# A change to a kernel

A Trainium2 kernel in raw Bass. Each change is traced through the code before it is run; then its result is given, and at the end why.

## The inputs

From the reference program:

~~~python
kernel_name = 'mk_adaln_ffn_d1_seqx_r4_d3d012'
_drawn_inputs = setup_inputs
def setup_inputs(seed: int=0):
    np.random.seed(seed)
    _w = jnp.asarray
    def _rec_inputs():
        import jax
        import jax.numpy as jnp
        _rk = jax.random.key(seed)
        x = -1.394e-06 + 0.9999 * jax.random.normal(jax.random.fold_in(_rk, 1), (4, 512, 512), jnp.float32)
        _lenS = 512 - jax.random.randint(jax.random.fold_in(_rk, 7), (4,), 0, max(1, 512 // 4) + 1, jnp.int32)
        _lenS2 = 512 - jax.random.randint(jax.random.fold_in(_rk, 8), (4,), 0, max(1, 512 // 4) + 1, jnp.int32)
        cond_2048 = -0.00499425 + 1.0058 * jax.random.normal(jax.random.fold_in(_rk, 11), (4, 512), jnp.float32)
        return (x, cond_2048)
    x, cond_2048 = _rec_inputs()
    def _L0_cond_setup():
        import jax, jax.numpy as jnp
        import numpy as np
        B, T, D = (16, 128, 512)
        key = jax.random.key(seed)
        k0, k1, k2, k3 = jax.random.split(key, 4)
        scale = 1.0 / np.sqrt(D)
        return {'initial_state': jax.random.normal(k0, (B, D), jnp.float32), 'inputs': jax.random.normal(k1, (B, T, D), jnp.float32), 'W_ih': jax.random.normal(k2, (D, 3 * D), jnp.float32) * scale, 'W_hh': jax.random.normal(k3, (D, 3 * D), jnp.float32) * scale, 'b_ih': jnp.zeros((3 * D,), jnp.float32), 'b_hh': jnp.zeros((3 * D,), jnp.float32)}
    _L0_cond_all = _L0_cond_setup()
    _L0_cond_in = {k: v for k, v in _L0_cond_all.items() if k in ('W_ih', 'W_hh', 'b_ih', 'b_hh')}
    del _L0_cond_all
    def _L0_ffn_setup():
        import jax, jax.numpy as jnp
        import numpy as np
        B, T, D, E, H = (4, 512, 512, 4, 2048)
        TOPK = 2
        CAPACITY_FACTOR = 1
        key = jax.random.key(seed)
        k0, k1, k2, k3 = jax.random.split(key, 4)
        x = jax.random.normal(k0, (B, T, D), dtype=jnp.float32)
        Wg = jax.random.normal(k1, (D, E), dtype=jnp.float32) * 0.02
        bg = jnp.zeros((E,), dtype=jnp.float32)
        W1 = jax.random.normal(k2, (E, D, H), dtype=jnp.float32) * (1.0 / np.sqrt(D))
        W2 = jax.random.normal(k3, (E, H, D), dtype=jnp.float32) * (1.0 / np.sqrt(H))
        return {'x': x, 'Wg': Wg, 'bg': bg, 'W1': W1, 'W2': W2}
    _L0_ffn_all = _L0_ffn_setup()
    _L0_ffn_in = {k: v for k, v in _L0_ffn_all.items() if k in ('Wg', 'bg', 'W1', 'W2')}
    del _L0_ffn_all
    return {'x': x, 'cond_2048': cond_2048, 'L0_cond_W_ih': _L0_cond_in['W_ih'], 'L0_cond_W_hh': _L0_cond_in['W_hh'], 'L0_cond_b_ih': _L0_cond_in['b_ih'], 'L0_cond_b_hh': _L0_cond_in['b_hh'], 'L0_ffn_Wg': _L0_ffn_in['Wg'], 'L0_ffn_bg': _L0_ffn_in['bg'], 'L0_ffn_W1': _L0_ffn_in['W1'], 'L0_ffn_W2': _L0_ffn_in['W2']}
def setup_inputs(seed=0):
    import zlib
    import numpy as np
    out = dict(_drawn_inputs(seed))
    spreads = {'L0_cond_b_ih': (0.0, 0.1), 'L0_cond_b_hh': (0.0, 0.1), 'L0_ffn_bg': (0.0, 0.1)}
    factors = {'cond_2048': 3.948}
    for name, (base, spread) in spreads.items():
        noise = np.random.default_rng([zlib.crc32(name.encode()), seed]).standard_normal(out[name].shape)
        drawn = base * np.exp(spread * noise) if base else spread * noise
        out[name] = jnp.asarray(drawn.astype(out[name].dtype))
    for name, factor in factors.items():
        out[name] = (out[name] * factor).astype(out[name].dtype)
    return out
~~~

## The kernel

This version passes the check below. Parts that the changes do not touch are left out, as marked.

~~~python
from contextlib import ExitStack
import numpy as np
import concourse.bass as bass
from concourse import mybir
ALU = mybir.AluOpType
ACT = mybir.ActivationFunctionType
AX = mybir.AxisListType
RMAX = bass.bass_isa.ReduceOp.max
F32 = mybir.dt.float32
F16 = mybir.dt.float16
BF16 = mybir.dt.bfloat16
I32 = mybir.dt.int32
P = 128
SEG = 16
BURN = 8
ROUGH = 20
FILLED = 24
# ... lines 18 to 24 stand in the diff
    NB, T, D = x.shape
    N = NB * T
    E, _, H = w1.shape
    CAP = N // E
    L = T // SEG
    COLS = NB * SEG
    KD = D // P
    KH = H // P
    NT = N // P
    NG = CAP // P
    ROW = D + E
    GCOLS = 512
# ... lines 37 to 42 stand in the diff
            return ctx.enter_context(nc.sbuf_tensor(name, shape, dt))
        def sem(name):
            return ctx.enter_context(nc.semaphore(name))
        ps = ctx.enter_context(nc.psum_tensor("ps", [P, 8, 512], F32))
# ... lines 47 to 50 left out
        gi = big[:, :].rearrange("p (n j g c) -> p n j g c", n=NC_, j=KD, g=3)
        CHUNK_GI = 3 * KD * GCOLS
        gi_rz = big[:, :].bitcast(F16).rearrange("p (n j q) -> p n j q", n=NC_, j=KD)[:, :, :, 0:4 * GCOLS].rearrange(
# ... lines 54 to 71 left out
        CHUNKS, CHUNK = 4, WM // 4
        whh_parts = wa[:, 0:KD * 3 * D].bitcast(F16).rearrange("p (k i m) -> p k i m", k=KD, i=2)
# ... lines 74 to 89 left out
        rz = gru_tmp(2 * KD * COLS).rearrange("p (j g c) -> p j g c", j=KD, g=2)
# ... lines 91 to 100 left out
        diag = sb("diag", [P, 2, P], BF16)
# ... lines 102 to 108 left out
        before = sb("before", [P, P], BF16)
        same = sb("same", [P, P], BF16)
        first_step = sb("first_step", [P, P], BF16)
        bih = sb("bih", [P, 12])
        bhh = sb("bhh", [P, 12])
        bsum = sb("bsum", [P, 12])
# ... lines 115 to 128 stand in the diff
        un_y = sb("un_y", [P, 1])
        un_gates = sb("un_gates", [P, 1])
        gates_scale = sb("gates_scale", [P, 1])
# ... lines 132 to 154 left out
        idx_out = sb("idx_out", [P, NG], I32)
        p_out = sb("p_out", [P, NG])
# ... lines 157 to 165 stand in the diff
            gathered tok_turned tokT_ready ffn1_mm hid_ready ffn2_mm y_ready scattered latched w_peak w_peak_all w_scaled w_high w_low prep hid_made hid_high y_scaled tok_high
            tables sp_waited pool_waited dve_waited pe_waited act_waited pool_consts""".split()
        S = {name: sem(name) for name in names}
# ... lines 169 to 171 left out
        S["x_loaded"] = [sem(f"x_loaded_{n}") for n in range(NC_)]
# ... lines 173 to 175 left out
        w_src = {W1: w1.rearrange("e (c p) h -> e p c h", p=P),
                 W2: w2.rearrange("e (c k p) d -> e p c k d", p=P, c=CHUNKS)}
        rows_dst = hs_rows.rearrange("(c n v) d -> v c n d", v=2, c=COLS)
        ROWS_B = 4
        HIGH, LOW = 0, 1
# ... lines 181 to 206 stand in the diff
            return KD * (i - ROUGH)
        MADE_ROUND, STEPS_ROUND = KD * (L + 1), KD * L
        FIRST = BURN + L
        MADE_F, LOWS_F, STEPS_F = made(FIRST), lows(FIRST), KD * FIRST
        @block.sync
        def _(sp):
            sp.dma_start(x_first, x_t[:, CHUNK_ORDER[0], :, :]).then_inc(S["x_loaded"][0], 16)
# ... lines 214 to 216 left out
            sp.dma_start(xT[:, 1, :, :], x_t[:, CHUNK_ORDER[1], :, :]).then_inc(S["x_loaded"][1], 16)
            for k in range(KD):
                sp.dma_start(whh_sb[:, k, :], whh_src[:, k, :]).then_inc(S["whh_loaded"][k], 16)
            for n in range(2, NC_):
                sp.dma_start(xT[:, n, :, :], x_t[:, CHUNK_ORDER[n], :, :]).then_inc(S["x_loaded"][n], 16)
            sp.wait_ge(S["x_loaded"][NC_ - 1], 16)
            sp.dma_start(out.rearrange("b t d -> (b t) d"), x.rearrange("b t d -> (b t) d")).then_inc(S["out_init"], 16)
            sp.wait_ge(S["gru_over"], 1)
            def load(which, e, fetched):
                for c in range(CHUNKS):
# ... lines 227 to 230 left out
                    src = w_src[which][bass.ds(e, 1), :, c]
                    if which == W1:
                        src = src.rearrange("o p h -> (o p) h")
                    else:
                        src = src.rearrange("o p k d -> (o p) k d")
                        dst = dst.rearrange("p (k d) -> p k d", d=D)
                    sp.dma_start(dst, src).then_inc(S["stage_loaded"][c], 16)
# ... lines 238 to 245 left out
            with sp.Fori(1, E) as e:
                load(W1, e, 2 * e)
                load(W2, e, 2 * e + 1)
            sp.wait_ge(S["out_init"], 16)
            sp.wait_ge(S["rows_stored"], 32 * (NT // ROWS_B))
            sp.wait_ge(S["scattered"], 16 * NG * E)
# ... lines 252 to 261 stand in the diff
                if m % 4 == 0:
                    pe.wait_ge(S["wih_loaded"][m // 4], 16)
                for k in range(KD):
                    mm = pe.matmul(ps[:, 4 + m % 4, :], wih_sb[:, k, m * P:(m + 1) * P], x_first[:, k, :],
                                   start=(k == 0), stop=(k == KD - 1))
                mm.then_inc(S["gi_mm"], 1)
            def fill(first, last):
                for n in range(first, last):
                    q = n // GI_MMS
                    tile, left = 12 + n // (KD * 3), n % (KD * 3)
                    k, product = divmod(left, 3)
                    w, t = PRODUCTS[product]
                    m = TILES[tile][1]
                    if left == 0:
                        if n % GI_MMS == 0:
                            pe.wait_ge(S["wih_split"], KD)
                            pe.wait_ge(S["x_split"], KD * (q + 1))
                        bank_free(tile)
                    mm = pe.matmul(ps[:, 4 + tile % 4, :], wih_parts[:, w, k, m * P:(m + 1) * P],
# ... lines 281 to 342 stand in the diff
                gates_rough(i % 2, i)
            pe.wait_ge(S["whh_ready"], WHH_PIECES)
            for i in range(ROUGH, FIRST + L):
                if i < FILLED:
                    fill(FILL_STEP * i, FILL_STEP * i + FILL_STEP)
                if i == ROUGH:
                    pe.wait_ge(S["gi_low"], 8 * 3)
# ... lines 350 to 357 stand in the diff
                        for u in range(2):
                            done = KD * STEPS_C * c + 4 * u
                            gates(u, c, bass.ds(2 * COLS * i + u * COLS, COLS), base + 8 * i + done,
                                  low_base + 8 * i + done, steps + 8 * i + done)
            def any_apart(count):
                pe.wait_ge(S["worst_ready"], count)
                pe.matmul(ps[0:1, 4, 0:1], worst[:, 2:3], ones[:, 0:1], start=True, stop=True).then_inc(S["worst_mm"], 1)
            any_apart(1)
            pe.wait_ge(S["flag_ready"], 1)
            pe.sem_inc(S["pe_waited"], 1)
            more = pe.value_load(flag[0:1, 0:1])
            with pe.If(more > 0):
                with pe.Fori(0, SEG - 1) as r:
                    pe.wait_ge(S["flag_ready"], r + 1)
                    pe.sem_inc(S["pe_waited"], 1)
# ... lines 373 to 381 left out
            for n in range(NT):
# ... lines 383 to 385 left out
                for k in range(KD):
                    mm = pe.matmul(turn_ps[:, n % 4, k // 2, k % 2, :], states_of(n, k), turn[:, k, :], start=True, stop=True)
                mm.then_inc(S["turned"], 1)
            with pe.Fori(0, SEARCH_PASSES) as i:
                pe.wait_ge(S["above_ready"], i + 1)
                for n in range(NT):
                    mm = pe.matmul(ps[:, 6, 0:E * NCAND], onesb[:, :], above[:, n, :, :].rearrange("p e c -> p (e c)"),
                                   start=(n == 0), stop=(n == NT - 1))
                mm.then_inc(S["total_mm"], 1)
            def earlier_count(bank, maskp, more):
# ... lines 396 to 401 left out
                mm = pe.matmul(o, first_step[:, :], maskp[:, :, NT:2 * NT], start=False, stop=not more)
                if more:
                    for n in range(NT):
                        mm = pe.matmul(o, onesb[:, :], gt[:, :, n:n + 1].to_broadcast([P, E, NT]), start=False,
# ... lines 406 to 411 left out
            def token_list(e):
                for n in range(NT):
                    pe.wait_ge(S["slots_ready"], NT * e + n + 1)
                    for g in range(NG):
                        mm = pe.matmul(ps[:, 6, g:g + 1], slots[:, n, g * P:(g + 1) * P], tok_id[:, n:n + 1],
                                       start=(n == 0 and g == 0), stop=(n == NT - 1), skip_group_check=True)
                mm.then_inc(S["list_mm"], 1)
            def turn_tokens(e):
                pe.wait_ge(S["gathered"], 16 * NG * e + 16 * NG)
                for g in range(NG):
                    for k in range(KD):
                        mm = pe.transpose(ps[:, 4 + g, k * P:(k + 1) * P], tokrow[:, g, k * P:(k + 1) * P],
                                          ident[:, :])
                    mm.then_inc(S["tok_turned"], 1)
            def expert(e, last):
                pe.wait_ge(S["tokT_ready"], NG * e + NG)
                pe.wait_ge(S["w_low"], 4 * CHUNKS * e + 2 * CHUNKS)
                for m in range(KH):
                    if m >= 2:
                        pe.wait_ge(S["hid_made"], KH * e + m - 1)
                    for k in range(KD):
                        for n, (w, t) in enumerate(PRODUCTS):
                            mm = pe.matmul(ps[:, m % 2, :], w1p[:, w, k, m * P:(m + 1) * P], tokT[:, t, k, :],
# ... lines 435 to 439 left out
                for g in range(NG):
                    if g >= 2:
                        pe.wait_ge(S["y_ready"], NG * e + g - 1)
                    for k in range(KH):
                        if g == 0:
                            pe.wait_ge(S["hid_ready"], KH * e + k + 1)
                        for n, (w, h) in enumerate(PRODUCTS):
                            mm = pe.matmul(ps[:, 2 + g % 2, :], hid[:, h, k, g * P:(g + 1) * P], w2p[:, w, k, :],
# ... lines 448 to 457 left out
        def _(act):
# ... lines 459 to 464 left out
            act.activation(worst[:, 3:4], ones[:, 0:1], ACT.Sigmoid).then_inc(S["tables"], 1)
            act.wait_ge(S["tables"], 1)
            act.wait_ge(S["bias_ready"], 1)
            def wih_high(k):
                act.activation(wih_parts[:, HIGH, k, :], wih_sb[:, k, :], ACT.Copy,
                               scale=scale[:, WIH:WIH + 1]).then_inc(S["wih_high"], 1)
            def whh_high(k):
                act.activation(whh_parts[:, k, HIGH, :], whh_sb[:, k, :], ACT.Copy,
                               scale=scale[:, WHH:WHH + 1]).then_inc(S["whh_high"], 1)
            def x_high(q, k):
# ... lines 475 to 500 stand in the diff
            wih_high(0)
            wih_high(1)
            first_tile(4)
            wih_high(2)
# ... lines 505 to 509 left out
            act.wait_ge(S["gates_known"], 1)
            whh_high(0)
            first_tile(7)
            whh_high(1)
            whh_high(2)
            first_tile(8)
# ... lines 516 to 548 stand in the diff
                    continue
                for t in range(12 + 3 * i // 2, 12 + 3 * (i + 1) // 2):
                    tile(t)
                if i % STEPS_C < KD and i < 2 * STEPS_C:
# ... lines 553 to 558 left out
            act.sem_inc(S["act_waited"], 1)
            more = act.value_load(flag[0:1, 0:1])
            with act.If(more > 0):
                with act.Fori(0, SEG - 1) as r:
                    act.wait_ge(S["flag_ready"], r + 1)
                    act.sem_inc(S["act_waited"], 1)
# ... lines 565 to 584 left out
            def hidden(e):
                for m in range(KH):
# ... lines 587 to 589 left out
                    act.activation(hid_full[:, m % HID_RING, :], ps[:, m % 2, :], ACT.Gelu,
                                   scale=un_hid_in[:, 0:1]).then_inc(S["hid_made"], 1)
                    act.wait_ge(S["hid_made"], KH * e + m + 1)
                    act.activation(hid[:, HIGH, m, :], hid_full[:, m % HID_RING, :], ACT.Copy,
                                   scale=hid_scale[:, 0:1]).then_inc(S["hid_high"], 1)
# ... lines 595 to 606 left out
        def _(pool):
# ... lines 608 to 619 left out
            pool.affine_select(out=columns[0:COLS], in_=columns[0:COLS], compare_op=ALU.is_ge, fill=1.0, base=0,
                               pattern=[[0, 2], [-1, COLS]], channel_multiplier=1).then_inc(S["consts_pool"], 1)
# ... lines 622 to 631 left out
            pool.memset(earlier[:, :, :], 0.0).then_inc(S["pool_consts"], 1)
            pool.wait_ge(S["pool_consts"], 6)
# ... lines 634 to 640 stand in the diff
            pool.partition_all_reduce(peak_all[:, X1:X1 + 1], peak[:, X1:X1 + 1], P, RMAX).then_inc(S["peak_known"], 1)
            pool.wait_ge(S["consts_dve"], 1)
# ... lines 643 to 649 stand in the diff
                def low_part(j):
                    pool.wait_ge(S["state_done"], base + (j + 1 - KD * (ROUGH - 1)))
# ... lines 652 to 662 stand in the diff
                    return lambda j: halves[:, i % 2, j, HIGH, :]
                if i < FIRST:
# ... lines 665 to 675 left out
            pool.sem_inc(S["pool_waited"], 1)
# ... lines 677 to 721 left out
        def _(dve):
# ... lines 723 to 727 left out
            dve.memset(halves[:, 0, :, :, :], 0.0).then_inc(S["high_ready"], KD)
            dve.sem_inc(S["rn_done"], KD)
# ... lines 730 to 734 left out
            dve.wait_ge(S["steps_made"], 1)
            dve.wait_ge(S["small_loaded"], 16 * 5)
# ... lines 737 to 742 stand in the diff
                ins.then_inc(S["chain"], 1)
                dve.wait_ge(S["chain"], link_n[0])
            def pow2(cols):
                link(dve.tensor_scalar(peak_all[:, cols], peak_all[:, cols], 1e-30, None, ALU.max))
# ... lines 747 to 753 left out
            dve.tensor_reduce(chunk_peak[:, 3:4], x_first, AX.XY, ALU.max, apply_absolute_value=True
                              ).then_inc(S["chain"], 1)
            for g in range(3):
                dve.wait_ge(S["wih_loaded"][g], 16)
                dve.tensor_reduce(chunk_peak[:, g:g + 1], wih_sb[:, :, g * D:(g + 1) * D], AX.XY, ALU.max,
                                  apply_absolute_value=True).then_inc(S["chain"], 1)
# ... lines 760 to 765 left out
            link(dve.tensor_reduce(peak[:, X0:X0 + 1], xT[:, 1, :, :], AX.XY, ALU.max, apply_absolute_value=True))
            dve.tensor_tensor(peak[:, X0:X0 + 1], peak[:, X0:X0 + 1], chunk_peak[:, 3:4], ALU.max)
            link(dve.tensor_reduce(peak[:, WIH:WIH + 1], chunk_peak[:, 0:3], AX.X, ALU.max))
# ... lines 769 to 785 stand in the diff
                dve.wait_ge(S["wih_high"], k + 1)
                dve.scalar_tensor_tensor(wih_parts[:, LOW, k, :], wih_sb[:, k, :], scale[:, WIH:WIH + 1],
                                         wih_parts[:, HIGH, k, :], ALU.mult, ALU.subtract).then_inc(S["wih_split"], 1)
            def x_low(qk):
# ... lines 790 to 796 stand in the diff
                ins = dve.tensor_reduce(chunk_peak[:, k:k + 1], whh_sb[:, k, :], AX.X, ALU.max, apply_absolute_value=True)
                if k < KD - 1:
# ... lines 799 to 804 left out
            dve.sem_inc(S["peak_ready"], 1)
            wih_low(KD - 1)
            rz_low(6)
            dve.wait_ge(S["peak_known"], 2)
# ... lines 809 to 814 left out
            dve.sem_inc(S["gates_known"], 1)
            for k in range(KD):
                x_low((0, k))
            rz_low(7)
            for n in range(2, NC_):
                dve.wait_ge(S["x_loaded"][n], 16)
            link(dve.tensor_reduce(peak[:, X1:X1 + 1], hx[:, 2 * KD * GCOLS:KD * N], AX.X, ALU.max,
# ... lines 822 to 828 stand in the diff
            for q in range(2):
                ins = dve.tensor_scalar(diag[:, q, :], ident[:, :], un_gi[:, q:q + 1], 1.0 / GI_TO, ALU.mult, ALU.mult)
            link(ins)
            dve.sem_inc(S["diag_ready"], 1)
            dve.sem_inc(S["gi_known"], 1)
            def whh_low(n):
                k, g = divmod(n, 3)
                cols = slice(g * D, (g + 1) * D)
                dve.wait_ge(S["whh_high"], k + 1)
                dve.scalar_tensor_tensor(whh_parts[:, k, LOW, cols], whh_sb[:, k, cols], scale[:, WHH:WHH + 1],
                                         whh_parts[:, k, HIGH, cols], ALU.mult, ALU.subtract).then_inc(S["whh_ready"], 1)
            def step(gi_n, after, src, base, low, moved=False, between=()):
                dst = 1 - src
                if moved:
                    old = lambda a, j: a[:, j, :, 0:SEG - 1]
                    ocand_, zh_ = ocand_s, zh_s
                    high_of = lambda j: halves_s[:, dst, j, HIGH, :, 1:SEG]
                else:
                    old = lambda a, j: a[:, j, :]
# ... lines 848 to 854 stand in the diff
                    dve.wait_ge(S["rn_done"], base + (KD + j + 1))
                    dve.tensor_tensor(cand_in[:, j, :], rn[:, j, :], gi_n(j), ALU.add).then_inc(S["candin_ready"], 1)
                def one_less_z(j):
                    dve.wait_ge(S["tanh_done"], base + j + 1)
                    dve.scalar_tensor_tensor(ocand[:, j, :], rz[:, j, 1, :], -1.0, cand[:, j, :],
                                             ALU.add, ALU.mult).then_inc(S["ocand_done"], 1)
                def blend(j):
                    dve.wait_ge(S["zh_done"], base + j + 1)
                    dve.wait_ge(S["ocand_done"], base + j + 1)
                    dve.scalar_tensor_tensor(high_of(j), old(ocand_, j), neg_scale[:, 0:1], old(zh_, j),
                                             ALU.mult, ALU.add).then_inc(S["high_ready"], 1)
                def keep_state(j):
                    dve.scalar_tensor_tensor(after(j), old(ocand_, j), neg_scale[:, 0:1], old(zh_, j),
                                             ALU.mult, ALU.add).then_inc(S["state_done"], 1)
                def first_column(after_too):
                    if after_too:
                        link(dve.tensor_scalar(hs_s[:, :, 0, :, 0:1], h0[:, :, :].unsqueeze(3),
                                               scale[:, STATE:STATE + 1], None, ALU.mult))
                    link(dve.tensor_scalar(halves_s[:, dst, :, HIGH, :, 0:1], h0[:, :, :].unsqueeze(3),
                                           scale[:, STATE:STATE + 1], None, ALU.mult))
# ... lines 875 to 889 stand in the diff
                for n, (f, j) in enumerate(exact if low else rough):
                    f(j)
# ... lines 892 to 898 stand in the diff
                    ins = dve.tensor_copy(starts(k), ends(k))
                ins.then_inc(S["start_saved"], 1)
                dve.wait_ge(S["start_saved"], 3 * count + 1)
                dve.tensor_copy(halves[:, 0, :, HIGH, :], starts_all).then_inc(S["start_saved"], 1)
                dve.wait_ge(S["start_saved"], 3 * count + 2)
                dve.sem_inc(S["high_ready"], KD)
                dve.tensor_tensor(halves[:, 0, :, LOW, :], starts_all, halves[:, 0, :, HIGH, :],
                                  ALU.subtract).then_inc(S["start_saved"], 1)
                dve.wait_ge(S["start_saved"], 3 * count + 3)
                dve.sem_inc(S["low_ready"], KD)
                dve.sem_inc(S["last_low_ready"], KD)
            def next_start(count):
                shift(count, lambda k: hs_s[:, k, L, :, 0:SEG - 1], lambda k: hs_s[:, k, 0, :, 1:SEG],
                      hs[:, :, 0, :])
            for i in range(FIRST + L):
                q, s = divmod(i, STEPS_C)
# ... lines 915 to 921 stand in the diff
                    after = lambda j, i=i: carried[:, (i + 1) % 2, j, :]
# ... lines 923 to 935 stand in the diff
                    with dve.Fori(0, STEPS_C // 2) as i:
                        for u in range(2):
                            slot = STEPS_C * c + 2 * i + (u + 1)
# ... lines 939 to 943 left out
            def check(count):
                dve.wait_ge(S["low_ready"], count * MADE_ROUND + (LOWS_F + MADE_ROUND))
                dve.wait_ge(S["state_done"], count * STEPS_ROUND + (STEPS_F + STEPS_ROUND - KD * (ROUGH - 1)))
# ... lines 947 to 978 left out
            def chunk_max(which, c, order):
                dve.wait_ge(S["stage_loaded"][c], 16 * order + 16)
                dve.tensor_reduce(chunk_peak[:, c:c + 1], stage[:, c * CHUNK:(c + 1) * CHUNK], AX.X, ALU.max,
                                  apply_absolute_value=True).then_inc(S["chunk_peaks"], 1)
# ... lines 983 to 1009 left out
            def w_low(which, c, order):
                dve.wait_ge(S["w_high"], CHUNKS * order + c + 1)
                cols = slice(c * CHUNK, (c + 1) * CHUNK)
# ... lines 1013 to 1072 left out
                dve.tensor_reduce(thr[:, :], keep[:, :, :], AX.X, ALU.max).then_inc(S["chain"], 1)
# ... lines 1074 to 1159 left out
    kd, steps = d // P, t // SEG
# ... lines 1161 to 1174 left out
def kernel(**inputs):
# ... lines 1176 to 1179 left out
    for name, a in laid_out(inputs).items():
        a = np.ascontiguousarray(a)
        arrays[f"in_{name}"] = a
        args.append(nc.dram_tensor(f"in_{name}", a.shape, mybir.dt.from_np(a.dtype), kind="ExternalInput").ap())
# ... lines 1184 to 1190 left out
~~~

## The check

Each version is built for the chip and then run in the instruction-level simulator with its race detector on. The run must end, and the outputs must be finite and agree with the reference within bounds. A version can fail by a data race, a semaphore race, a deadlock, NaN or inf, wrong values, a read of memory that it has not written, or a refusal by the build. The simulator fills memory that was never written with NaN and refuses most reads of bytes that still belong to an earlier tile. The race detector takes semaphore waits and drains, with what follows from them, as order. Queue order serves between TensorE's matmuls and transposes, except in the row-tile case below; on another engine it does not order a compute instruction's write after an earlier compute instruction's read, whatever the distance. It also counts as data races, when nothing orders them, two engines on one PSUM bank and 32-partition quadrant, reads included; two matmuls from different row tiles of one tiling mode into one bank and quadrant; and two Pool instructions in which different Q7 cores both read or both write the same 16 partitions, the cores being counted from each operand's start partition. A wait on an engine's compute instruction covers its earlier compute instructions. Most reads of SBUF or PSUM bytes last written under another tensor's name are refused, padding included.

## Change 1, to the kernel above

~~~diff
--- before.py
+++ after.py
@@ -18,7 +18,7 @@
 TOL = float(2.0 ** -20)
 SCALE_TO = 10
 HIDDEN_TO = float(2.0 ** -16)
-WHH, STATE, W1, W2, WIH, X0, X1 = range(7)
+WHH, STATE, W1, W2, WIH, X0, BIAS, X1 = range(8)
 SEARCH_BITS = 3
 SEARCH_PASSES = 10
 def gru_moe(nc, x, x_t, cond_t, w_ih, w_hh, b_ih, b_hh, wg, bg, w1, w2, hs_rows, out):
@@ -37,6 +37,7 @@
     NC_ = N // GCOLS
     STEPS_C = GCOLS // COLS
     NCAND = 2 ** SEARCH_BITS
+    GI_RING = 3
     assert 2 * COLS == P and KD == 4 and NC_ == 4 and STEPS_C == BURN == 8 and NG == 4 and E == 4
     with ExitStack() as ctx:
         def sb(name, shape, dt=F32):
@@ -115,14 +116,17 @@
         h0 = sb("h0", [P, KD, NB])
         wg_sb = sb("wg_sb", [P, KD, E])
         bg_sb = sb("bg_sb", [P, E])
-        peak = sb("peak", [P, 7])
-        peak_all = sb("peak_all", [P, 7])
-        scale = sb("scale", [P, 7])
-        unscale = sb("unscale", [P, 7])
+        peak = sb("peak", [P, 8])
+        peak_all = sb("peak_all", [P, 8])
+        scale = sb("scale", [P, 8])
+        unscale = sb("unscale", [P, 8])
         un_gi = sb("un_gi", [P, 2])
-        first_scale = sb("first_scale", [P, 1])
+        gi_scale = sb("gi_scale", [P, 2])
+        bias_gi = sb("bias_gi", [P, 2, 8])
+        gi_full = sb("gi_full", [P, GI_RING, GCOLS])
         bsum_g = sb("bsum_g", [P, 12])
         warm = sb("warm", [P, 1])
+        bias_room = sb("bias_room", [P, 1])
         chunk_peak = sb("chunk_peak", [P, 4])
         hid_scale = sb("hid_scale", [P, 1])
         un_hid_in = sb("un_hid_in", [P, 1])
@@ -157,9 +161,8 @@
         turn = sb("turn", [P, KD, P + E])
         turn_ps = ps[:, :, 0:2 * (P + E)].rearrange("p (n b) (k c) -> p n b k c", b=2, k=2)
         gate_ps = ps[:, 0:4, 0:3 * COLS].rearrange("p j (g c) -> p j g c", g=3)
-        update_ps = ps[:, 4:8, 0:COLS]
         names = """small_loaded out_init consts_pool consts_dve bias_ready
-             gi_mm gi_high gi_low gi_n_done diag_ready r_done z_done gates_known gi_known x_known wih_high wih_split whh_high x_high x_split peak_ready peak_known chain whh_ready zh_done warmed high_ready state_done low_ready last_low_ready gates_mm rn_done
+             gi_mm gi_high gi_low gi_kept diag_ready sig_done gates_known gi_known x_known wih_high wih_split whh_high x_high x_split peak_ready peak_known chain whh_ready zh_done warmed high_ready state_done low_ready last_low_ready gates_mm rn_done
             candin_ready tanh_done ocand_done start_saved check_a worst_ready worst_mm flag_ready
             gru_over turned probs_in rows_copied rows_stored steps_made exp_in exp_done
             above_ready turn_ready shares_added chunk_peaks total_mm masks_ready eq_mm sel_ready pos_mm pos_ready slots_ready list_mm idx_ready
@@ -181,26 +184,31 @@
         W2_SPLIT_AT = (4, 6, 8, 10)
         PRODUCTS = ((HIGH, HIGH), (HIGH, LOW), (LOW, HIGH))
         INJECT = 2
-        ORDER = ((INJECT, 0, 0), (INJECT, 1, 0), (HIGH, 0, 0), (INJECT, 2, 0), (HIGH, 1, 0), (HIGH, 2, 0),
-                 (HIGH, 2, 1), (HIGH, 1, 1), (INJECT, 3, 0), (HIGH, 0, 1), (HIGH, 3, 0), (HIGH, 3, 1),
-                 (LOW, 0, 0), (HIGH, 1, 2), (HIGH, 0, 2), (LOW, 0, 1), (HIGH, 0, 3), (LOW, 0, 2),
-                 (LOW, 1, 1), (LOW, 0, 3), (HIGH, 1, 3), (LOW, 1, 0), (LOW, 1, 3), (LOW, 1, 2),
-                 (HIGH, 2, 2), (HIGH, 2, 3), (LOW, 2, 3), (LOW, 2, 1), (LOW, 2, 2), (LOW, 2, 0),
-                 (HIGH, 3, 2), (LOW, 3, 1), (HIGH, 3, 3), (LOW, 3, 2), (LOW, 3, 3), (LOW, 3, 0))
+        ORDER = ((INJECT, 0, 0), (INJECT, 1, 0), (HIGH, 1, 0), (INJECT, 2, 0), (HIGH, 0, 0), (HIGH, 2, 0),
+                 (INJECT, 3, 0), (HIGH, 0, 1), (HIGH, 1, 1), (LOW, 1, 0), (HIGH, 2, 1), (LOW, 2, 0),
+                 (LOW, 0, 0), (HIGH, 2, 2), (HIGH, 1, 2), (HIGH, 0, 2), (LOW, 1, 1), (LOW, 0, 1),
+                 (HIGH, 0, 3), (LOW, 0, 2), (LOW, 0, 3), (LOW, 2, 2), (LOW, 1, 2), (HIGH, 1, 3),
+                 (LOW, 1, 3), (LOW, 2, 3), (LOW, 2, 1), (HIGH, 2, 3), (HIGH, 3, 0), (LOW, 3, 0),
+                 (HIGH, 3, 2), (HIGH, 3, 3), (HIGH, 3, 1), (LOW, 3, 2), (LOW, 3, 3), (LOW, 3, 1))
         FILLS = (13, 2, 2, 1)
         FILL_STEP = sum(FILLS)
         GI_MMS = 12 * KD * 3
         assert FILL_STEP * STEPS_C == GI_MMS
         CHUNK_ORDER = (3, 0, 1, 2)
         WHH_PIECES = 3 * KD
-        INJECT_AT = 12
+        WHH_AT = {5: (0, 1), 6: (2, 3), 7: (4, 5), 8: (6, 7), 13: (8, 9), 14: (10,), 15: (11,)}
         GI_TO = float(2.0 ** -16)
+        BIAS_TO = float(2.0 ** -8)
+        LOW_BY = "PPDD"
+        POOL_LOWS = LOW_BY.count("P")
         TILES = tuple((CHUNK_ORDER[0], m) for m in range(12)) + tuple(
             (c, 4 * g + j) for c in CHUNK_ORDER[1:] for j in range(KD) for g in range(3))
         def rz_count(t):
             return sum(m < 8 for _, m in TILES[:t])
-        def n_count(t):
-            return t - rz_count(t)
+        def split_by(i):
+            return 12 + 3 * (i + (i % STEPS_C == STEPS_C - 1)) // 2
+        def x_scale(q):
+            return scale[:, X1:X1 + 1] if q else scale[:, X0:X0 + 1]
         def made(i):
             return KD * i
         def lows(i):
@@ -252,10 +260,8 @@
         @block.tensor
         def _(pe):
             def bank_free(t):
-                if t >= 4 and TILES[t - 4][1] < 8:
-                    pe.wait_ge(S["gi_low"], rz_count(t - 3))
-                elif t >= 4:
-                    pe.wait_ge(S["gi_n_done"], n_count(t - 3))
+                if t >= 4:
+                    pe.wait_ge(S["gi_kept"], t - 3)
             pe.wait_ge(S["x_loaded"][0], 16)
             for m in range(12):
                 bank_free(m)
@@ -281,62 +287,49 @@
                                    x_parts[:, q, t, k, :], start=(left == 0), stop=(left == KD * 3 - 1))
                     if left == KD * 3 - 1:
                         mm.then_inc(S["gi_mm"], 1)
-            def gate_of(j, g, apart):
-                return update_ps[:, j, :] if g == 1 and apart else gate_ps[:, j, g, :]
-            def unit(h, j, k, src, products, stop, apart):
+            def unit(h, j, k, src, products, stop):
                 for w in products:
                     for g in range(3):
-                        mm = pe.matmul(gate_of(j, g, apart), whh_parts[:, k, w, (4 * g + j) * P:(4 * g + j + 1) * P],
+                        mm = pe.matmul(gate_ps[:, j, g, :], whh_parts[:, k, w, (4 * g + j) * P:(4 * g + j + 1) * P],
                                        halves[:, src, k, h, :], start=False,
                                        stop=(stop and w == products[-1]), skip_group_check=True)
                 if stop:
                     mm.then_inc(S["gates_mm"], 1)
-            def inject(j, c, cols, parts, steps, apart):
+            def inject(j, c, cols, parts, steps):
                 pe.wait_ge(S["rn_done"], steps + j + 1)
-                pe.wait_ge(S["z_done"], steps + j + 1)
-                scaled = diag[:, 1 if c in (1, 2) else 0, :]
                 for part in parts:
-                    if apart:
-                        for g in range(2):
-                            pe.matmul(gate_of(j, g, True), scaled, gi_rz[:, c, j, part, g, cols],
-                                      start=(part == HIGH), stop=False, skip_group_check=True)
-                    else:
-                        pe.matmul(gate_ps[:, j, 0:2, :], scaled, gi_rz[:, c, j, part, :, cols],
-                                  start=(part == HIGH), stop=False, skip_group_check=True)
+                    pe.matmul(gate_ps[:, j, 0:2, :], diag[:, 1 if c in (1, 2) else 0, :], gi_rz[:, c, j, part, :, cols],
+                              start=(part == HIGH), stop=False, skip_group_check=True)
             def place(i):
                 return (i // STEPS_C + CHUNK_ORDER[0]) % NC_, slice(i % STEPS_C * COLS, (i % STEPS_C + 1) * COLS)
             def gates_rough(src, i):
                 n = FILL_STEP * i
                 for k in range(KD):
-                    if k == 0:
-                        fill(n, n + INJECT_AT)
-                        if i % STEPS_C == 0:
-                            pe.wait_ge(S["gi_high"], 8 * (i // STEPS_C) + 8)
-                        for j in range(KD):
-                            inject(j, *place(i), (HIGH,), KD * i, False)
-                        fill(n + INJECT_AT, n + FILLS[0])
-                    else:
-                        fill(n + sum(FILLS[:k]), n + sum(FILLS[:k + 1]))
+                    fill(n + sum(FILLS[:k]), n + sum(FILLS[:k + 1]))
+                    if k == 0 and i % STEPS_C == 0:
+                        pe.wait_ge(S["gi_high"], 8 * (i // STEPS_C) + 8)
                     pe.wait_ge(S["high_ready"], made(i) + k + 1)
                     for j in range(KD):
-                        unit(HIGH, j, k, src, (HIGH,), k == KD - 1, False)
-            def gates(src, c, cols, base, low_base, steps, apart=True):
+                        if k == 0:
+                            inject(j, *place(i), (HIGH,), KD * i)
+                        unit(HIGH, j, k, src, (HIGH,), k == KD - 1)
+            def gates(src, c, cols, base, low_base, steps):
                 seen = set()
                 done = dict.fromkeys(range(KD), 0)
                 for h, j, k in ORDER:
                     if h == INJECT:
-                        inject(j, c, cols, (HIGH, LOW), steps, apart)
+                        inject(j, c, cols, (HIGH, LOW), steps)
                         continue
                     if (h, k) not in seen:
                         seen.add((h, k))
                         if h == HIGH:
                             pe.wait_ge(S["high_ready"], base + k + 1)
-                        elif k < KD - 1:
-                            pe.wait_ge(S["low_ready"], low_base + k + 1)
                         else:
-                            pe.wait_ge(S["last_low_ready"], low_base + KD)
+                            by = LOW_BY[k]
+                            pe.wait_ge(S["low_ready" if by == "P" else "last_low_ready"],
+                                       low_base + LOW_BY[:k].count(by) + 1)
                     done[j] += 1
-                    unit(h, j, k, src, (HIGH, LOW) if h == HIGH else (HIGH,), done[j] == 2 * KD, apart)
+                    unit(h, j, k, src, (HIGH, LOW) if h == HIGH else (HIGH,), done[j] == 2 * KD)
             pe.wait_ge(S["diag_ready"], 1)
             pe.wait_ge(S["whh_high"], KD)
             for i in range(ROUGH):
@@ -350,8 +343,7 @@
                 if i == FILLED:
                     pe.wait_ge(S["gi_high"], 8 * NC_)
                     pe.wait_ge(S["gi_low"], 8 * NC_)
-                    pe.wait_ge(S["gi_n_done"], KD * NC_)
-                gates(i % 2, *place(i), made(i), lows(i), KD * i, i >= FILLED)
+                gates(i % 2, *place(i), made(i), lows(i), KD * i)
             def run(base, low_base, steps):
                 for c in range(NC_):
                     with pe.Fori(0, STEPS_C // 2) as i:
@@ -475,26 +467,30 @@
                 if q > 0 and k == 0:
                     act.wait_ge(S["x_split"], KD * q)
                 act.activation(x_parts[:, q, HIGH, k, :], xT[:, q + 1, k, :], ACT.Copy,
-                               scale=scale[:, X0 + min(q, 1):X0 + min(q, 1) + 1]).then_inc(S["x_high"], 1)
-            def first_tile(m):
-                act.wait_ge(S["gi_mm"], m + 1)
-                if m < 8:
-                    act.activation(gi_rz[:, CHUNK_ORDER[0], m % 4, HIGH, m // 4, :], ps[:, 4 + m % 4, :], ACT.Copy,
-                                   scale=first_scale[:, 0:1]).then_inc(S["gi_high"], 1)
-                else:
-                    act.activation(gi[:, CHUNK_ORDER[0], m % 4, 2, :], ps[:, 4 + m % 4, :], ACT.Identity,
-                                   bias=bsum_g[:, m:m + 1], scale=gates_scale[:, 0:1]).then_inc(S["gi_n_done"], 1)
-            def tile(t):
+                               scale=x_scale(q)).then_inc(S["x_high"], 1)
+            def keep_tile(t, q, sc, g_sc):
                 c, m = TILES[t]
                 act.wait_ge(S["gi_mm"], t + 1)
                 if m < 8:
-                    act.activation(gi_rz[:, c, m % 4, HIGH, m // 4, :], ps[:, 4 + t % 4, :], ACT.Copy, scale=GI_TO
-                                   ).then_inc(S["gi_high"], 1)
+                    if rz_count(t) >= GI_RING:
+                        act.wait_ge(S["gi_low"], rz_count(t) - GI_RING + 1)
+                    act.activation(gi_full[:, rz_count(t) % GI_RING, :], ps[:, 4 + t % 4, :], ACT.Identity,
+                                   bias=bias_gi[:, q, m:m + 1], scale=sc).then_inc(S["gi_kept"], 1)
                 else:
                     act.activation(gi[:, c, m % 4, 2, :], ps[:, 4 + t % 4, :], ACT.Identity, bias=bsum_g[:, m:m + 1],
-                                   scale=un_gi[:, 1 if c in (1, 2) else 0:2 if c in (1, 2) else 1]
-                                   ).then_inc(S["gi_n_done"], 1)
-            act.sem_inc(S["z_done"], KD)
+                                   scale=g_sc).then_inc(S["gi_kept"], 1)
+            def first_tile(m):
+                keep_tile(m, 0, gi_scale[:, 0:1], gates_scale[:, 0:1])
+                if m < 8:
+                    act.wait_ge(S["gi_kept"], m + 1)
+                    rz_high(m)
+            def rz_high(t):
+                c, m = TILES[t]
+                act.activation(gi_rz[:, c, m % 4, HIGH, m // 4, :], gi_full[:, rz_count(t) % GI_RING, :], ACT.Copy
+                               ).then_inc(S["gi_high"], 1)
+            def tile(t):
+                q = 1 if TILES[t][0] in (1, 2) else 0
+                keep_tile(t, q, GI_TO, un_gi[:, q:q + 1])
             act.wait_ge(S["x_known"], 1)
             for m in range(4):
                 first_tile(m)
@@ -516,33 +512,20 @@
             whh_high(3)
             for m in range(9, 12):
                 first_tile(m)
-            def step(base, apart=True):
-                def reset_gate(j):
+            def step(base):
+                def sig(j):
                     act.wait_ge(S["gates_mm"], base + j + 1)
-                    act.activation(rz[:, j, 0, :], gate_ps[:, j, 0, :], ACT.Sigmoid, bias=bsum[:, j:j + 1],
-                                   scale=un_gates[:, 0:1]).then_inc(S["r_done"], 1)
-                def update_gate(j):
-                    if apart:
-                        act.wait_ge(S["gates_mm"], base + j + 1)
-                    else:
-                        act.wait_ge(S["rn_done"], base + (KD + j + 1))
-                    act.activation(rz[:, j, 1, :], update_ps[:, j, :] if apart else gate_ps[:, j, 1, :], ACT.Sigmoid, bias=bsum[:, KD + j:KD + j + 1],
-                                   scale=un_gates[:, 0:1]).then_inc(S["z_done"], 1)
+                    act.activation(rz[:, j, :, :], gate_ps[:, j, 0:2, :], ACT.Sigmoid,
+                                   scale=un_gates[:, 0:1]).then_inc(S["sig_done"], 1)
                 def tanh(j):
                     act.wait_ge(S["candin_ready"], base + j + 1)
                     act.activation(cand[:, j, :], cand_in[:, j, :], ACT.Tanh,
                                    scale=un_gates[:, 0:1]).then_inc(S["tanh_done"], 1)
-                alone = ((reset_gate, 0), (update_gate, 0), (reset_gate, 1), (update_gate, 1), (tanh, 0),
-                         (reset_gate, 2), (tanh, 1), (update_gate, 2), (reset_gate, 3), (tanh, 2),
-                         (update_gate, 3), (tanh, 3))
-                shared = ((reset_gate, 0), (reset_gate, 1), (update_gate, 0), (tanh, 0), (reset_gate, 2),
-                          (update_gate, 1), (tanh, 1), (reset_gate, 3), (update_gate, 2), (tanh, 2),
-                          (update_gate, 3), (tanh, 3))
-                for f, j in (alone if apart else shared):
+                for f, j in ((sig, 0), (sig, 1), (sig, 2), (tanh, 0), (tanh, 1), (sig, 3), (tanh, 2), (tanh, 3)):
                     f(j)
             act.wait_ge(S["gi_known"], 1)
             for i in range(FIRST + L):
-                step(KD * i, i >= FILLED)
+                step(KD * i)
                 if i == 2 * STEPS_C:
                     act.wait_ge(S["whh_ready"], WHH_PIECES)
                 if i >= FILLED:
@@ -634,7 +617,7 @@
             pool.affine_select(out=earlier[:, :, :], in_=earlier[:, :, :], compare_op=ALU.is_ge, fill=1.0, base=0,
                                pattern=[[-1, E], [1, E]], channel_multiplier=0).then_inc(S["consts_pool"], 1)
             pool.wait_ge(S["peak_ready"], 1)
-            pool.partition_all_reduce(peak_all[:, WIH:X0 + 1], peak[:, WIH:X0 + 1], P, RMAX).then_inc(S["peak_known"], 1)
+            pool.partition_all_reduce(peak_all[:, WIH:BIAS + 1], peak[:, WIH:BIAS + 1], P, RMAX).then_inc(S["peak_known"], 1)
             pool.wait_ge(S["peak_ready"], 2)
             pool.partition_all_reduce(peak_all[:, 0:2], peak[:, 0:2], P, RMAX).then_inc(S["peak_known"], 1)
             pool.wait_ge(S["peak_ready"], 3)
@@ -643,7 +626,7 @@
             pool.tensor_tensor(warm[:, :], ones[:, 0:1], ones[:, 0:1], ALU.mult).then_inc(S["warmed"], 1)
             def step(before, after, dst, base, low):
                 def carry(j):
-                    pool.wait_ge(S["z_done"], base + (KD + j + 1))
+                    pool.wait_ge(S["sig_done"], base + (j + 1))
                     if not isinstance(base, int):
                         pool.sem_inc(S["pool_waited"], 1)
                     pool.tensor_tensor(zh[:, j, :], rz[:, j, 1, :], before(j), ALU.mult).then_inc(S["zh_done"], 1)
@@ -652,11 +635,11 @@
                     if not isinstance(base, int):
                         pool.sem_inc(S["pool_waited"], 1)
                     pool.tensor_tensor(halves[:, dst, j, LOW, :], after(j), halves[:, dst, j, HIGH, :], ALU.subtract
-                                       ).then_inc(S["low_ready"], 2 if j == KD - 2 else 1)
+                                       ).then_inc(S["low_ready"], 1 + (KD - POOL_LOWS if j == POOL_LOWS - 1 else 0))
                 for j in range(KD):
                     carry(j)
                 if low:
-                    for j in range(KD - 1):
+                    for j in range(POOL_LOWS):
                         low_part(j)
             def held(i):
                 if i < ROUGH:
@@ -737,6 +720,7 @@
             dve.tensor_tensor(bsum[:, 0:8], bih[:, 0:8], bhh[:, 0:8], ALU.add)
             dve.tensor_copy(bsum[:, 8:12], bih[:, 8:12]).then_inc(S["bias_ready"], 1)
             dve.wait_ge(S["bias_ready"], 1)
+            dve.tensor_reduce(peak[:, BIAS:BIAS + 1], bsum[:, 0:8], AX.X, ALU.max, apply_absolute_value=True)
             link_n = [0]
             def link(ins):
                 link_n[0] += 1
@@ -769,17 +753,29 @@
             dve.sem_inc(S["peak_ready"], 1)
             dve.tensor_reduce(peak[:, STATE:STATE + 1], h0[:, :, :], AX.XY, ALU.max, apply_absolute_value=True)
             dve.wait_ge(S["peak_known"], 1)
+            link(dve.tensor_scalar(peak_all[:, WIH:WIH + 1], peak_all[:, WIH:WIH + 1], 1e-30, None, ALU.max))
+            link(dve.reciprocal(bias_room[:, :], peak_all[:, WIH:WIH + 1]))
+            link(dve.scalar_tensor_tensor(bias_room[:, :], peak_all[:, BIAS:BIAS + 1], BIAS_TO, bias_room[:, :],
+                                          ALU.mult, ALU.mult))
+            link(dve.tensor_tensor(peak_all[:, X0:X0 + 1], peak_all[:, X0:X0 + 1], bias_room[:, :], ALU.max))
             pow2(slice(WIH, X0 + 1))
-            link(dve.scalar_tensor_tensor(first_scale[:, :], scale[:, WIH:WIH + 1], GI_TO, scale[:, X0:X0 + 1],
-                                          ALU.mult, ALU.mult))
+            def gi_scales(q):
+                link(dve.scalar_tensor_tensor(gi_scale[:, q:q + 1], scale[:, WIH:WIH + 1], GI_TO,
+                                              scale[:, X0 if q == 0 else X1:(X0 if q == 0 else X1) + 1],
+                                              ALU.mult, ALU.mult))
+                link(dve.tensor_scalar(bias_gi[:, q, :], bsum[:, 0:8], gi_scale[:, q:q + 1], None, ALU.mult))
+            gi_scales(0)
             dve.sem_inc(S["x_known"], 1)
+            def rz_high(t):
+                c, m = TILES[t]
+                dve.wait_ge(S["gi_kept"], t + 1)
+                dve.tensor_copy(gi_rz[:, c, m % 4, HIGH, m // 4, :], gi_full[:, rz_count(t) % GI_RING, :]
+                                ).then_inc(S["gi_high"], 1)
             def rz_low(t):
                 c, m = TILES[t]
                 dve.wait_ge(S["gi_high"], rz_count(t + 1))
-                dve.scalar_tensor_tensor(gi_rz[:, c, m % 4, LOW, m // 4, :], ps[:, 4 + t % 4, :],
-                                         first_scale[:, 0:1] if t < 12 else GI_TO,
-                                         gi_rz[:, c, m % 4, HIGH, m // 4, :], ALU.mult, ALU.subtract
-                                         ).then_inc(S["gi_low"], 1)
+                dve.tensor_tensor(gi_rz[:, c, m % 4, LOW, m // 4, :], gi_full[:, rz_count(t) % GI_RING, :],
+                                  gi_rz[:, c, m % 4, HIGH, m // 4, :], ALU.subtract).then_inc(S["gi_low"], 1)
             for m in range(4):
                 rz_low(m)
             def wih_low(k):
@@ -790,7 +786,7 @@
                 q, k = qk
                 dve.wait_ge(S["x_high"], KD * q + k + 1)
                 dve.scalar_tensor_tensor(x_parts[:, q, LOW, k, :], xT[:, q + 1, k, :],
-                                         scale[:, X0 + min(q, 1):X0 + min(q, 1) + 1],
+                                         x_scale(q),
                                          x_parts[:, q, HIGH, k, :], ALU.mult, ALU.subtract).then_inc(S["x_split"], 1)
             for k in range(KD):
                 dve.wait_ge(S["whh_loaded"][k], 16)
@@ -822,7 +818,9 @@
                                    apply_absolute_value=True))
             dve.sem_inc(S["peak_ready"], 1)
             dve.wait_ge(S["peak_known"], 3)
+            link(dve.tensor_tensor(peak_all[:, X1:X1 + 1], peak_all[:, X1:X1 + 1], bias_room[:, :], ALU.max))
             pow2(slice(X1, X1 + 1))
+            gi_scales(1)
             dve.tensor_tensor(un_gi[:, 0:1], unscale[:, WIH:WIH + 1], unscale[:, X0:X0 + 1], ALU.mult)
             link(dve.tensor_tensor(un_gi[:, 1:2], unscale[:, WIH:WIH + 1], unscale[:, X1:X1 + 1], ALU.mult))
             link(dve.tensor_scalar(un_gi[:, :], un_gi[:, :], gates_scale[:, 0:1], None, ALU.mult))
@@ -848,7 +846,7 @@
                     ocand_, zh_ = ocand, zh
                     high_of = lambda j: halves[:, dst, j, HIGH, :]
                 def reset(j):
-                    dve.wait_ge(S["r_done"], base + j + 1)
+                    dve.wait_ge(S["sig_done"], base + j + 1)
                     dve.scalar_tensor_tensor(rn[:, j, :], gate_ps[:, j, 2, :], bhn_s[:, j:j + 1], rz[:, j, 0, :],
                                              ALU.add, ALU.mult).then_inc(S["rn_done"], 1)
                 def candidate_in(j):
@@ -875,15 +873,16 @@
                 def other_work(j):
                     for f, n in between:
                         f(n)
-                def last_low(j):
+                def low_part(j):
                     dve.wait_ge(S["state_done"], base + (j + 1 - KD * (ROUGH - 1)))
                     whole = hs[:, j, 0, :] if moved else after(j)
                     dve.tensor_tensor(halves[:, dst, j, LOW, :], whole, halves[:, dst, j, HIGH, :], ALU.subtract
-                                      ).then_inc(S["last_low_ready"], KD)
-                exact = ((reset, 0), (candidate_in, 0), (reset, 1), (candidate_in, 1), (one_less_z, 0), (blend, 0),
-                         (reset, 2), (one_less_z, 1), (candidate_in, 2), (blend, 1), (reset, 3), (candidate_in, 3),
-                         (keep_state, 0), (keep_state, 1), (one_less_z, 2), (one_less_z, 3), (blend, 2), (keep_state, 2),
-                         (blend, 3), (keep_state, 3))
+                                      ).then_inc(S["last_low_ready"], 1 + (POOL_LOWS if j == KD - 1 else 0))
+                exact = ((reset, 0), (candidate_in, 0), (reset, 1), (candidate_in, 1), (reset, 2),
+                         (one_less_z, 0), (candidate_in, 2), (blend, 0), (keep_state, 0), (one_less_z, 1),
+                         (reset, 3), (blend, 1), (candidate_in, 3), (one_less_z, 2), (keep_state, 1), (blend, 2),
+                         (one_less_z, 3), (keep_state, 2), (blend, 3), (keep_state, 3), (low_part, 2),
+                         (low_part, 3))
                 rough = ((reset, 0), (candidate_in, 0), (reset, 1), (candidate_in, 1), (one_less_z, 0), (reset, 2),
                          (blend, 0), (candidate_in, 2), (one_less_z, 1), (reset, 3), (blend, 1), (candidate_in, 3),
                          (one_less_z, 2), (blend, 2), (one_less_z, 3), (blend, 3), (other_work, 0))
@@ -892,7 +891,6 @@
                     if moved and n == 0:
                         first_column(low)
                 if low:
-                    last_low(KD - 1)
                     other_work(0)
             def shift(count, ends, starts, starts_all):
                 for k in range(KD):
@@ -915,7 +913,7 @@
                 c, cols = (q + CHUNK_ORDER[0]) % NC_, slice(s * COLS, (s + 1) * COLS)
                 moved = i in (BURN - 1, FIRST - 1)
                 if s == 0 and i <= FILLED:
-                    dve.wait_ge(S["gi_n_done"], KD * (q + 1))
+                    dve.wait_ge(S["gi_kept"], 12 * (q + 1))
                 if moved and i == FIRST - 1:
                     after = lambda j: hs_s[:, j, 0, :, 1:SEG]
                 elif i < FIRST:
@@ -923,13 +921,14 @@
                 else:
                     after = lambda j, i=i: hs[:, j, i - FIRST + 1, :]
                 between = []
-                if 0 < i < FILLED:
-                    until = 3 * (i + 1) if i == FILLED - 1 else 3 * i
-                    between += [(rz_low, t) for t in range(12 + 3 * (i - 1) // 2, 12 + until // 2) if TILES[t][1] < 8]
-                if s < KD and q < 2:
-                    between.append((x_low, (q + 1, s)))
-                if KD <= i < KD + WHH_PIECES:
-                    between.append((whh_low, i - KD))
+                if i < FILLED:
+                    for t in range(split_by(i - 1), split_by(i)):
+                        if TILES[t][1] < 8:
+                            between += [(rz_high, t), (rz_low, t)]
+                if 1 <= s <= KD and q < 2:
+                    between.append((x_low, (q + 1, s - 1)))
+                for n in WHH_AT.get(i, ()):
+                    between.append((whh_low, n))
                 step(lambda j, c=c, cols=cols: gi[:, c, j, 2, cols], after, i % 2, KD * i, i >= ROUGH - 1, moved, between)
             def run(steps):
                 with dve.Fori(0, NC_) as c:
~~~

### Trace

1. Hunks in order.
- Constants: BIAS=6, X1=7; `GI_RING = 3`; peak tensors widen to 8 columns.
- New SBUF tensors `gi_scale`, `bias_gi`, `gi_full`, `bias_room`; `first_scale` and `update_ps` go.
- Semaphores `gi_n_done`, `r_done`, `z_done` go; `gi_kept`, `sig_done` come.
- New ORDER, WHH_AT, LOW_BY, `split_by`, `x_scale`.
- PE: `bank_free` on `gi_kept`; the update gate stays in banks 0-3; injection is simpler; LOW waits are split two and two.
- ACT: tiles go to `gi_full` with bias, and one Sigmoid covers both gates.
- Pool: reduces columns 4:7; carry waits on `sig_done`; two low parts.
- DVE: bias peak, `rz_high`, `low_part` 2 and 3, new exact order, new `between`.

2. Are the peaks complete when Pool reads columns 4:7? WIH, X0 and BIAS are written by DVE. The BIAS reduction follows `dve.wait_ge(S["bias_ready"], 1)`, and later `link` waits cover it before `dve.sem_inc(S["peak_ready"], 1)`. `peak_all[:, 7:8]` is reduced alone for X1. Every column read has a writer.

3. Scale algebra. First tiles: PSUM holds the raw product, scaled by `gi_scale[:, 0]` = s_w·2^-16·s_x. Later tiles are already scaled by s_w·s_x and take GI_TO. The bias takes the matching `gi_scale[:, q]`, with q=1 for chunks 1 and 2. CHUNK_ORDER (3,0,1,2) gives chunk 0 x part q=0, hence X0, and chunks 1 and 2 X1 through `x_scale`. The diagonal un_gi/GI_TO undoes exactly that and adds gates_scale. The Sigmoid loses its bias because bsum columns 0:8 now sit in gi. The n gate keeps `bsum_g`. The room bound caps a stored bias below 2^14, inside fp16. The values agree.

4. `gi_scales(0)` is linked before `x_known`, and `gi_scales(1)` before `gi_known`; ACT waits on both before use. `bias_gi[:, q, m:m+1]` is a [P,1] operand. The DVE operations on [P,1] columns are ordinary.

5. Ring of three: can the first tiles stall? `first_tile(3)` waits gi_low ≥ 1, given by `rz_low(0)`, which follows x_known. `first_tile(4)`, (5), (6) need 2, 3, 4, all from the loop `for m in range(4)`. `first_tile(7)` needs 5, from `rz_low(4)`, whose place is left out, though `rz_low(6)` prints before the `gates_known` increment that ACT awaits. Slot r is rewritten only after gi_low ≥ r-2, so the reader of r-3 is done; that low pass itself followed gi_high, covering the ACT read as well.

6. Do the later tiles line up? ACT after step i makes tiles 12+3i//2 up to 12+3(i+1)//2. Step 0: 12; step 1: 13, 14; step 7: 22, 23. DVE takes split_by(i-1) to split_by(i): split_by(-1)=12, split_by(0)=12, split_by(1)=13, split_by(2)=15, split_by(6)=21, split_by(7)=24, split_by(8)=24. Step 7 therefore takes 21, 22, 23 and step 8 none. Step 15 takes 33-35, step 23 45-47.
- ACT tile 16 (step 3) needs gi_low 9, `rz_low(12)`, done at DVE step 1. Tile 22 (step 7) needs 13, tile 18, DVE step 5. Tile 25 (step 9) needs 15, tile 21, DVE step 7.
- Tiles 22 and 23 at DVE step 7 wait for ACT after its step 7. All DVE outputs that ACT step 7 needs precede `other_work`, last in `rough`. PE issues tile 23's last product, n=143, in step 7 before its last `high_ready` wait. No cycle.

7. PE at step 8: `fill` begins tile 24, needing gi_kept ≥ 21 and x_split ≥ 8. `x_low` (1,0..3) now runs at i=1..4, after ACT's x_high at 0..3. For q=2, i=9..12 meets x_split 12 before step 16. It then waits gi_high 16, supplied at DVE step 7. Step 20 needs gi_low 24, DVE step 15. Step 24 needs 32, from step 23, where `other_work(0)` runs under `if low`.

8. Is dropping the wait `gi_n_done` on PE safe? Banks 4-7 are no longer written by steps. DVE waits `gi_kept` 12(q+1) at s=0, up to 48 at i=24, before reading the n tile. `any_apart` writes bank 4 after `worst_ready`, which follows DVE work that saw gi_kept 48.

9. WHH_AT covers pieces 0-11 once, the last at i=15. ACT after step 16 waits whh_ready 12, and DVE's writes into chunk 2 wait gi_kept from there. If whh storage lies under that chunk, which is not printed, the order still holds.

10. ORDER: each j must end in turn, since `sig` waits base+j+1. With INJECT entries counted, j=0 ends at (LOW,0,3), place 21; j=1 at (LOW,1,3), 25; j=2 at (HIGH,2,3), 28; j=3 at (LOW,3,1), 36. Each has four HIGH and four LOW. Each injection precedes its units, so `start` clears the bank's bits once, as the Trainium skill's page on PSUM describes, and gate 2 then overwrites before accumulating.

11. LOW counts. Pool adds 1, then 1+2: 4 per step. DVE adds 1, then 1+2: 4. PE waits low_ready +1, +2 for k=0, 1 and last_low_ready +1, +2 for k=2, 3. Value +2 needs the second increment in both cases. LOW k is first met in order 0, 1, 2, 3. The shift still adds KD to both, after `check` waits for the full count.

12. Overwrites in a step. PE injects bank j after `rn_done` of the previous step; that reset waited `sig_done`, so both PSUM readers are past. The Sigmoid rewrites rz[j] only after all k of `high_ready`, each blend having waited zh_done and ocand_done. Does Pool's carry overwrite `zh` while `keep_state(3)` reads it? Gate j=0 ends only after (LOW,0,3), which waited `low_part(3)`, which waited keep_state(3). `low_part(2)` writes halves that PE read a step earlier, and gates_mm orders that.

13. DVE exact order against ACT's sig0, sig1, sig2, tanh0, tanh1, sig3, tanh2, tanh3: `reset 2` needs sig2, `one_less_z 0` needs tanh0, `reset 3` sig3, then tanh2 after candidate 2. No loop. Each indexed semaphore is raised in j order. `low_part` reads HIGH after a state_done wait that covers its blend. Pool's base drops KD together with ACT's preset.

14. Space: `gi_full` adds 6144 bytes per partition and the rest little over 100. The total cannot be formed because most allocations are left out. Uses of removed names in unseen lines cannot be checked either.

15. Nothing printed fails. The riskiest new access is ACT rewriting a `gi_full` slot that DVE reads; `act.wait_ge(S["gi_low"], rz_count(t) - GI_RING + 1)` closes it. What remains is the unseen SBUF total. The forecast is a pass.

Verdict before the run: it passes the check (chance of passing: 84 in 100).

### Result

The version passed the check.

## Why change 1 passed

A near version read memory that it had not written, or went out of bounds:

~~~text
RuntimeError: Attempt to read data for sbuf tensor scale (id: 28) accessed memory that's uninitialized
~~~

From that version to this one:

~~~diff
--- before.py
+++ after.py
@@ -206,4 +206,8 @@
         def rz_count(t):
             return sum(m < 8 for _, m in TILES[:t])
+        def split_by(i):
+            return 12 + 3 * (i + (i % STEPS_C == STEPS_C - 1)) // 2
+        def x_scale(q):
+            return scale[:, X1:X1 + 1] if q else scale[:, X0:X0 + 1]
         def made(i):
             return KD * i
@@ -464,5 +468,5 @@
                     act.wait_ge(S["x_split"], KD * q)
                 act.activation(x_parts[:, q, HIGH, k, :], xT[:, q + 1, k, :], ACT.Copy,
-                               scale=scale[:, X0 + min(q, 1):X0 + min(q, 1) + 1]).then_inc(S["x_high"], 1)
+                               scale=x_scale(q)).then_inc(S["x_high"], 1)
             def keep_tile(t, q, sc, g_sc):
                 c, m = TILES[t]
@@ -783,5 +787,5 @@
                 dve.wait_ge(S["x_high"], KD * q + k + 1)
                 dve.scalar_tensor_tensor(x_parts[:, q, LOW, k, :], xT[:, q + 1, k, :],
-                                         scale[:, X0 + min(q, 1):X0 + min(q, 1) + 1],
+                                         x_scale(q),
                                          x_parts[:, q, HIGH, k, :], ALU.mult, ALU.subtract).then_inc(S["x_split"], 1)
             for k in range(KD):
@@ -918,7 +922,6 @@
                     after = lambda j, i=i: hs[:, j, i - FIRST + 1, :]
                 between = []
-                if 0 < i < FILLED:
-                    until = 3 * (i + 1) if i == FILLED - 1 else 3 * i
-                    for t in range(12 + 3 * (i - 1) // 2, 12 + until // 2):
+                if i < FILLED:
+                    for t in range(split_by(i - 1), split_by(i)):
                         if TILES[t][1] < 8:
                             between += [(rz_high, t), (rz_low, t)]
~~~

The likeliest break was renumbering. `WHH, STATE, W1, W2, WIH, X0, BIAS, X1 = range(8)` makes X0 5, BIAS 6 and X1 7, so X1 is no longer X0 + 1.

The near version still sliced `scale[:, X0 + min(q, 1):X0 + min(q, 1) + 1]`. For q = 1 and 2 that is column 6, BIAS. The printed `pow2` calls cover `slice(WIH, X0 + 1)`, columns 4 and 5, and `slice(X1, X1 + 1)`, column 7. BIAS appears only in `peak` and `peak_all`. The message names `scale` as uninitialized. It does not name the instruction; likely it is the first q = 1 `x_high` on ACT, since `x_low` waits for that.

In the kernel before the change X1 was 6, so the same slice hit X1's own column.

`return scale[:, X1:X1 + 1] if q else scale[:, X0:X0 + 1]` selects by name, and both the ACT and the DVE split call it. Column 7 is ready in time: `pow2(slice(X1, X1 + 1))` precedes `dve.sem_inc(S["gi_known"], 1)`, and ACT passes `act.wait_ge(S["gi_known"], 1)` before its step loop, whose condition `i % STEPS_C < KD` matches the later x parts.

The deciding rule, no read of unwritten memory, comes from the check and the message. `pow2`'s body after its first line is left out.

On a chip. No chip run of this version is shown, and a pass in the simulator leaves that open.

The trace in hindsight. The forecast was right. Step 3 decided it, matching "chunks 1 and 2 X1 through `x_scale`", with step 4 ordering the scales before `gi_known`. Neither asked what column X0 + 1 had become, and step 15 ranked the `gi_full` ring as riskiest instead.

Step 6, "Tiles 22 and 23 at DVE step 7 wait for ACT": tile 23 has m = 11, so `if TILES[t][1] < 8` skips it; only 22 of that pair waits.

Step 14, "the rest little over 100": the printed shapes add 16 + 8 + 64 + 4 = 92 bytes, 88 net of `first_scale`.

Steps 5, 7, 9 and 11 lean on left-out lines: where `rz_low(4)` stands, ACT's x parts, whh storage, `check`'s remainder. The pass settles the space doubt and the leftover names.

To carry over. When a new index constant is inserted between two others, look for arithmetic such as `X0 + min(q, 1)` that relied on their being adjacent, and check that each column it now selects is written before it is read.
